# A change to a kernel

A Trainium2 kernel in raw Bass. Each change is traced through the code before it is run; then its result is given, and at the end why.

## The inputs

The reference program's inputs, by name, type and shape:

~~~text
x: float32 [100000, 16]
src: int32 [150000]
dst: int32 [150000]
L0_gnn_W1: float32 [64, 32]
L0_gnn_b1: float32 [64]
L0_gnn_W2: float32 [16, 64]
L0_gnn_b2: float32 [16]
L1_gnn_W_enc0: float32 [16, 128]
L1_gnn_b_enc0: float32 [128]
L1_gnn_W_enc1: float32 [128, 128]
L1_gnn_b_enc1: float32 [128]
L1_gnn_W_conv: float32 [128, 128]
L1_gnn_b_conv: float32 [128]
L1_gnn_ln_g: float32 [128]
L1_gnn_ln_b: float32 [128]
L1_gnn_W_dec0: float32 [128, 128]
L1_gnn_b_dec0: float32 [128]
L1_gnn_W_dec1: float32 [128, 16]
L1_gnn_b_dec1: float32 [16]
~~~

## The kernel

This version passes the check below. Parts that the changes do not touch are left out, as marked.

~~~python
import concourse.bass as bass
from concourse import mybir
from contextlib import ExitStack
F32 = mybir.dt.float32
F16 = mybir.dt.float16
I32 = mybir.dt.int32
ALU = mybir.AluOpType
ACT = mybir.ActivationFunctionType
AX = mybir.AxisListType.X
P = 128
D0 = 16
HID = 64
# ... lines 13 to 16 left out
ET = 8
LN_EPS = 1e-5
FAR = 1 << 20
class Steps:
    def __init__(self, eng, sem):
        self.eng, self.sem, self.base, self.n, self.per = eng, sem, 0, 0, 0
    def begin(self, k):
        if isinstance(k, int) and k == 0:
# ... lines 25 to 33 left out
class Block:
    def __init__(self, i, h, lag):
        back = -((h - lag) // 2)
        self.h = (h - lag) % 2
        self.turn = i - back if isinstance(i, int) else (i + (-back) if back else i)
        self.k = 2 * i + (h - lag)
    def after(self, n):
        return not isinstance(self.k, int) or self.k >= n
def staged(eng, stages, n):
    def at(i, h, wanted):
        for lag, work in stages:
            if wanted(lag):
                work(Block(i, h, lag))
    most = max(lag for lag, _ in stages)
    first = -(-(most + 2) // 2)
    for i in range(min(first, n)):
        for h in range(2):
            at(i, h, lambda lag: 2 * i + h >= lag)
    if n > first:
        with eng.Fori(first, n) as i:
            for h in range(2):
                at(i, h, lambda lag: True)
    for i in range(n, n + (most + 1) // 2):
        for h in range(2):
            at(i, h, lambda lag: 2 * n <= 2 * i + h < 2 * n + lag)
def spread(ap, n):
    return ap.unsqueeze(len(ap.shape)).to_broadcast([*ap.shape, n])
def along(ap, n):
    return ap.unsqueeze(1).to_broadcast([ap.shape[0], n, ap.shape[1]])
def turns(eng, body, n):
    body(0)
    if n > 1:
        with eng.Fori(1, n) as i:
            body(i)
def live_turns(eng, body, more_sb, n):
    more = eng.value_load(more_sb[0:1, 0:1], min_val=0, max_val=n - 1)
    body(0)
    if n > 1:
        with eng.Fori(1, n) as i:
            with eng.If(i <= more):
                body(i)
            eng.nop()
    return more
def wait_apart(eng, sem, value, passed):
    eng.wait_ge(sem, value)
    eng.sem_inc(passed, 1)
def cleared_after(nc, ctx, prefix=""):
    made = []
    def clear():
        nc.clear_and_free_semaphores(made)
        nc.all_engine_barrier()
    ctx.callback(clear)
    def sem(name):
        made.append(nc.alloc_semaphore(prefix + name))
        return made[-1]
    return sem
class Shapes:
    def __init__(self, N, E):
        self.N, self.E = N, E
        unit = 2 * WIDE
        self.S = -(-N // (P * unit)) * unit
        self.NP = P * self.S
        self.PAD = self.NP - 1
        self.TRASH = self.NP
        self.L = -(-E // (P * ET)) * ET
        self.PAIRS = -(-E // (2 * ET * P))
        self.CAP = (self.PAIRS + 1) * 2 * ET * P
        assert N < self.NP and self.S % (2 * SLOTS) == 0 and self.S // 2 <= 512
        assert self.NP + 2 * P < FAR and self.CAP < FAR
def phase_edges(nc, K, z, src, dst, T, x):
    S, L, half = z.S, z.L, z.S // 2
    with ExitStack() as ctx:
        sb = lambda n, s, d: ctx.enter_context(nc.sbuf_tensor(n, s, d))
        sem = lambda n: ctx.enter_context(nc.semaphore(n))
        ends = sb("a_ends", [P, 2, L], I32)
        endf = sb("a_endf", [P, 2, L], F32)
        quo = sb("a_quo", [P, 2, L], F32)
        quo_i = sb("a_quo_i", [P, 2, L], I32)
        tmp = sb("a_tmp", [P, 2, L], F32)
        keys = sb("a_keys", [P, L, 5], F32)
        item = sb("a_item", [P, L, 3], I32)
        kept = sb("a_kept", [P, L], F32)
        rank = sb("a_rank", [P, L], F32)
        onesL = sb("a_onesL", [P, L], F32)
        base = sb("a_base", [P, 4], F32)
        count_f = sb("a_count_f", [P, 2], F32)
        count_i = sb("a_count_i", [P, 2], I32)
        fill = sb("a_fill", [P, 2 * z.CAP // P], I32)
        keyb = [sb(f"a_keyb{h}", [P, ET, 5], F32) for h in range(2)]
# ... lines 123 to 128 stand in the diff
        zero = sb("a_zero", [P, S * D0 // 4], F32)
        zero16 = sb("a_zero16", [P, P], F16)
        ps = [ctx.enter_context(nc.psum_tensor(f"a_ps{j}", [P, 512], F32)) for j in range(6)]
        psb = ctx.enter_context(nc.psum_tensor("a_psb", [P, 4], F32))
        ends_ready = sem("a_ends_ready"); ends_padded = sem("a_ends_padded"); zero_ready = sem("a_zero_ready")
        step = sem("a_step"); totals = sem("a_totals"); bases = sem("a_bases")
        fill_ready = sem("a_fill_ready"); filled = sem("a_filled")
# ... lines 136 to 142 stand in the diff
        block = ctx.enter_context(nc.Block())
        NB = L // ET
        TURN = NB // 2
        full = z.E // L
        rest = z.E - full * L
        nfull = z.N // S
        nrest = z.N - nfull * S
        @block.sync
        def _(sp):
            sp.wait_ge(ends_padded, 1)
            for a, v in enumerate((src, dst)):
                sp.dma_start(ends[0:full, a, :], v[0:full * L].rearrange("(p c) -> p c", c=L)).then_inc(ends_ready, 16)
                sp.dma_start(ends[full:full + 1, a, 0:rest], v[full * L:z.E].rearrange("(p c) -> p c", p=1)).then_inc(ends_ready, 16)
            sp.wait_ge(fill_ready, 1)
            sp.dma_start(T["edges"].rearrange("(p c) w -> p (c w)", p=P), fill[:, :]).then_inc(filled, 16)
            sp.wait_ge(zero_ready, 1)
            for name in ("acc_s", "acc_d"):
                for q in range(4):
                    w = S * D0 // 4
                    sp.dma_start(T[name][0:z.NP, :].rearrange("(p s) f -> p (s f)", s=S)[:, q * w:(q + 1) * w], zero[:, :]).then_inc(zeroed, 16)
                sp.dma_start(T[name][z.NP:z.NP + 2 * P, :].rearrange("(p a) f -> p (a f)", a=2), zero[:, 0:2 * D0]).then_inc(zeroed, 16)
            sp.dma_start(T["acc"][z.NP:z.NP + 2 * P, :].rearrange("(p a) f -> p (a f)", a=2), zero[:, 0:2 * D]).then_inc(zeroed, 16)
            sp.dma_start(T["x"][0:z.N, :], x[:, :]).then_inc(zeroed, 16)
            left = z.NP - z.N
            sp.dma_start(T["x"][z.N:z.NP, :].rearrange("(p c) f -> p (c f)", c=D0), zero[0:left // D0, 0:D0 * D0]).then_inc(zeroed, 16)
            sp.wait_ge(items_ready, 1)
            def body(i):
                for h in range(2):
                    if not isinstance(i, int):
                        sp.wait_ge(self_ready, i * (2 * ET) + (h - 1) * ET)
                    c = (2 * i + h) * ET
                    sp.dma_start(keyb[h][:, :, :], keys[:, bass.ds(c, ET), :]).then_inc(keyb_ready[h], 16)
                    if not isinstance(i, int):
                        sp.wait_ge(packed[h], i * (16 * ET))
                    sp.dma_start(itemb[h][:, :, :], item[:, bass.ds(c, ET), :]).then_inc(itemb_ready[h], 16)
            turns(sp, body, TURN)
            if NB % 2:
                sp.wait_ge(self_ready, (NB - 2) * ET)
                sp.dma_start(keyb[0][:, :, :], keys[:, L - ET:L, :]).then_inc(keyb_ready[0], 16)
                sp.wait_ge(packed[0], TURN * 16 * ET)
                sp.dma_start(itemb[0][:, :, :], item[:, L - ET:L, :]).then_inc(itemb_ready[0], 16)
            sp.wait_ge(attr_ready, 1)
            sp.dma_start(T["attr"].rearrange("(p s) f -> p s f", s=S), attr[:, :, :]).then_inc(stored, 16)
            sp.wait_ge(stored, 16)
            sp.wait_ge(filled, 16)
            sp.wait_ge(zeroed, 16 * 13)
        @block.gpsimd
        def _(pool):
            pool.memset(ends[:, :, :], z.PAD).then_inc(ends_padded, 1)
            pool.memset(fill[:, :], z.PAD).then_inc(fill_ready, 1)
            def scatter(h, n):
                pool.wait_ge(filled, 16)
                wait_apart(pool, itemb_ready[h], n, K["passed"])
                for j in range(ET):
                    pool.indirect_dma_start(
                        T["edges"][:, :], bass.IndirectOffsetOnAxis(ap=itemb[h][:, j, 0:1], axis=0),
                        itemb[h][:, j, 1:3], None, bounds_check=z.CAP - 1, oob_is_err=False,
                    ).then_inc(packed[h], 16)
            def body(i):
                for h in range(2):
                    scatter(h, 16 * (i + 1))
            turns(pool, body, TURN)
            if NB % 2:
                scatter(0, 16 * (TURN + 1))
            pool.wait_ge(packed[0], 16 * ET * ((NB + 1) // 2))
# ... lines 208 to 224 stand in the diff
        @block.vector
        def _(dve):
            v = nc.vector
            st = Steps(dve, step)
            v.memset(zero[:, :], 0.0).then_inc(zero_ready, 1)
            v.memset(onesL[:, :], 1.0)
            st.link(v.memset(zero16[:, :], 0.0))
            dve.wait_ge(ends_ready, 64)
            v.tensor_copy(item[:, :, 1:3].rearrange("p c a -> p a c"), ends[:, :, :])
            st.link(v.tensor_copy(endf[:, :, :], ends[:, :, :]))
            st.link(v.tensor_scalar(quo[:, :, :], endf[:, :, :], 1.0 / S, None, ALU.mult))
            st.link(v.tensor_copy(quo_i[:, :, :], quo[:, :, :]))
            st.link(v.tensor_copy(quo[:, :, :], quo_i[:, :, :]))
            st.link(v.scalar_tensor_tensor(tmp[:, :, :], quo[:, :, :], -float(S), endf[:, :, :], ALU.mult, ALU.add))
            st.link(v.tensor_scalar(tmp[:, :, :], tmp[:, :, :], 0.0, None, ALU.is_lt))
            st.link(v.tensor_tensor(quo[:, :, :], quo[:, :, :], tmp[:, :, :], ALU.subtract))
            st.link(v.scalar_tensor_tensor(tmp[:, :, :], quo[:, :, :], -float(S), endf[:, :, :], ALU.mult, ALU.add))
            st.link(v.tensor_scalar(tmp[:, :, :], tmp[:, :, :], float(S), None, ALU.is_ge))
# ... lines 243 to 249 stand in the diff
            st.link(v.tensor_copy(count_f[:, 0:1], rank[:, L - 1:L]))
            v.tensor_copy(count_f[:, 1:2], rank[:, L - 1:L]).then_inc(totals, 1)
            dve.wait_ge(bases, 1)
            st.link(v.tensor_copy(base[:, 0:2], psb[:, 0:2]))
            st.link(v.tensor_scalar(rank[:, :], rank[:, :], base[:, 0:1], -1.0, ALU.add, ALU.add))
            st.link(v.scalar_tensor_tensor(rank[:, :], keys[:, :, 4], float(FAR), rank[:, :], ALU.mult, ALU.add))
            st.link(v.tensor_copy(item[:, :, 0], rank[:, :]))
            both = 2 * ET * P
            st.link(v.tensor_scalar(base[:, 2:3], base[:, 1:2], -1.0, 0.0, ALU.add, ALU.max))
            st.link(v.tensor_copy(count_i[:, 0:1], base[:, 2:3]))
            st.link(v.tensor_scalar(K["more"][:, :], count_i[:, 0:1], both.bit_length() - 1, None, ALU.logical_shift_right))
            v.tensor_copy(count_i[:, 1:2], K["more"][:, :]).then_inc(items_ready, 1)
            def hot(h, n, first):
                dve.wait_ge(keyb_ready[h], n)
                for j in range(ET):
                    q = j % 2
                    if not (first and h == 0 and j < 2):
# ... lines 267 to 273 stand in the diff
                for h in range(2):
                    hot(h, 16 * (i + 1), isinstance(i, int))
            turns(dve, body, TURN)
            if NB % 2:
                hot.base = TURN * 2 * ET
                hot(0, 16 * (TURN + 1), False)
            dve.wait_ge(hist_done, 1)
            for k in range(3):
                for q in range(2):
                    last = v.tensor_copy(hist[:, k, q * half:(q + 1) * half], ps[2 * k + q][:, 0:half])
            st.link(last)
            st.link(v.tensor_tensor(root[:, 0, :], hist[:, 0, :], hist[:, 1, :], ALU.add))
            v.tensor_scalar(root[:, 0, :], root[:, 0, :], 1e-5, None, ALU.max)
            v.tensor_scalar(root[:, 1, :], hist[:, 1, :], 1.0, None, ALU.add).then_inc(deg_ready, 1)
            dve.wait_ge(roots, 1)
            st.link(v.reciprocal(root[:, :, :], root[:, :, :]))
            v.tensor_copy(attr[:, :, 0:2].rearrange("p s a -> p a s"), root[:, :, :])
            v.tensor_scalar(hist[:, 0, :], hist[:, 2, :], 2.0, None, ALU.mult)
            st.link(v.tensor_scalar(hist[:, 1, :], hist[:, 2, :], 1.0, None, ALU.add))
            st.link(v.tensor_tensor(hist[:, 0:2, :], hist[:, 0:2, :], root[:, :, :], ALU.mult))
            v.tensor_tensor(attr[:, :, 2:4].rearrange("p s a -> p a s"), hist[:, 0:2, :], root[:, :, :], ALU.mult).then_inc(attr_ready, 1)
        @block.tensor
        def _(pe):
            t = nc.tensor
            pe.wait_ge(totals, 1)
            t.matmul(psb[:, 0:1], K["before"][:, :], count_f[:, 0:1], start=True, stop=True)
            t.matmul(psb[:, 1:2], K["ones"][:, :], count_f[:, 1:2], start=True, stop=True).then_inc(bases, 1)
            for j in range(6):
                t.matmul(ps[j][:, 0:half], zero16[:, :], K["iota"][:, 0:half], start=True, stop=False)
# ... lines 303 to 310 stand in the diff
                                        hot_slot[q][:, slot, w * half:(w + 1) * half], start=False, stop=False)
                last.then_inc(hot_used, 1)
            def body(i):
                for j in range(2 * ET):
                    add(i * (2 * ET) + j + 1, j)
            turns(pe, body, TURN)
            if NB % 2:
                for j in range(ET):
                    add(TURN * 2 * ET + j + 1, j)
            for j in range(6):
                last = t.matmul(ps[j][:, 0:half], zero16[:, :], K["iota"][:, 0:half], start=False, stop=True)
            last.then_inc(hist_done, 1)
def phase_constants(nc, K, z, w):
    with ExitStack() as ctx:
        sb = lambda n, s, d: ctx.enter_context(nc.sbuf_tensor(n, s, d))
        sem = cleared_after(nc, ctx)
        wide = sb("c_wide", [P, max(z.S, P)], I32)
        diff = sb("c_diff", [P, P], I32)
        chan = sb("c_chan", [P, ET], I32)
        patterns = sem("c_patterns"); cleared = sem("c_cleared"); loaded = sem("c_loaded")
        made = sem("c_made")
        block = ctx.enter_context(nc.Block())
        @block.gpsimd
        def _(pool):
            pool.iota(wide[:, :], [[1, max(z.S, P)]], base=0, channel_multiplier=0)
            pool.iota(diff[:, :], [[1, P]], base=0, channel_multiplier=-1)
            pool.iota(chan[:, :], [[0, ET // 2], [P, 2]], base=z.TRASH, channel_multiplier=1).then_inc(patterns, 1)
        @block.vector
        def _(dve):
            v = nc.vector
            for name in ("w_ref", "w_ref_out", "w_self_a", "w_self_b", "w_enc0"):
                last = v.memset(K[name][...], 0.0)
            last.then_inc(cleared, 1)
            v.memset(K["ones"][:, :], 1.0)
            v.memset(K["eps"][:, :], LN_EPS)
            dve.wait_ge(patterns, 1)
            v.tensor_copy(K["iota"][:, :], wide[:, :])
            v.tensor_copy(K["trash"][:, :], chan[:, :])
            v.tensor_scalar(K["ident"][:, :], diff[:, :], 0.0, None, ALU.is_equal)
            v.tensor_scalar(K["earlier"][:, :], diff[:, :], 0.0, None, ALU.is_lt)
            v.tensor_scalar(K["before"][:, :], diff[:, :], 0.0, None, ALU.is_gt).then_inc(made, 1)
        @block.sync
        def _(sp):
            n = 0
            def load(out, in_):
                sp.dma_start(out, in_, allow_slow_non_contiguous=True).then_inc(loaded, 16)
            sp.wait_ge(cleared, 1)
            own = w["L0_gnn_W1"][:, 0:D0].rearrange("m k -> k m")
            other = w["L0_gnn_W1"][:, D0:2 * D0].rearrange("m k -> k m")
            W2T = w["L0_gnn_W2"].rearrange("o h -> h o")
            load(K["w_ref"][0:D0, 0:HID], own)
            load(K["w_ref"][0:D0, HID:P], other)
            load(K["w_ref"][TW:TW + D0, 0:HID], other)
            load(K["w_ref"][TW:TW + D0, HID:P], own)
            load(K["w_ref_out"][0:HID, 0:D0], W2T)
            load(K["w_ref_out"][HID:P, D0:2 * D0], W2T)
            n += 6
            for j in range(SLOTS):
                rows = slice(D0 * j, D0 * (j + 1))
                cols = slice(HID * (j % 2), HID * (j % 2 + 1))
                load(K["w_self_a"][rows, j // 2, cols], own)
                load(K["w_self_b"][rows, j // 2, cols], other)
                load(K["w_enc0"][rows, j, :], w["L1_gnn_W_enc0"])
                n += 3
            for a in range(2):
                load(K["b_ref"][HID * a:HID * (a + 1), :], w["L0_gnn_b1"].rearrange("(m a) -> m a", a=1))
                load(K["b_ref_out"][:, D0 * a:D0 * (a + 1)], w["L0_gnn_b2"].partition_broadcast(P))
                n += 2
            for name in ("enc1", "conv", "dec0", "dec1"):
                load(K["w_" + name][:, :], w["L1_gnn_W_" + name])
                n += 1
            for name, col in (("b_enc0", "b_enc0"), ("b_dec0", "b_dec0"), ("b_enc1", "b_enc1_col"),
                              ("ln_g", "ln_g_col"), ("ln_b", "ln_b_col")):
                load(K[col][:, :], w["L1_gnn_" + name].rearrange("(m a) -> m a", a=1))
                n += 1
            for name in ("b_enc1", "b_conv", "b_dec1", "ln_g", "ln_b"):
                load(K[name][:, :], w["L1_gnn_" + name].partition_broadcast(P))
                n += 1
            sp.wait_ge(loaded, 16 * n)
def normalise(v, st, act_turn, x, sums, centred, square, out, width, n):
# ... lines 391 to 399 left out
def phase_rows(nc, K, z, T):
    S, W = z.S, WIDE
    with ExitStack() as ctx:
        sb = lambda n, s, d: ctx.enter_context(nc.sbuf_tensor(n, s, d))
        sem = cleared_after(nc, ctx)
# ... lines 405 to 413 left out
        block = ctx.enter_context(nc.Block())
        TURN = S // (2 * W)
        slots = lambda t, k: t[0:z.NP, :].rearrange("(p s) f -> p s f", s=S)[:, bass.ds(k * W, W), :]
        @block.sync
        def _(sp):
            def body(i):
                for h in range(2):
                    if not isinstance(i, int):
# ... lines 422 to 426 left out
        def _(dve):
            v = nc.vector
            st = Steps(dve, step)
            def body(i):
                st.begin(i)
                for h in range(2):
                    dve.wait_ge(loaded[h], 32 * i + 32)
                    if not isinstance(i, int):
# ... lines 435 to 440 left out
        def _(act):
            def body(i):
                for h in range(2):
                    act.wait_ge(var_ready, 2 * i + h + 1)
                    nc.scalar.activation(sums[:, 3, :], sums[:, 2, :], ACT.Sqrt, bias=K["eps"][:, 0:1],
                                         scale=1.0 / D0).then_inc(root_ready, 1)
# ... lines 447 to 451 left out
def phase_reflect_edges(nc, K, z, T):
    B = ET * P
    with ExitStack() as ctx:
        sb = lambda n, s, d: ctx.enter_context(nc.sbuf_tensor(n, s, d))
        sem = lambda n: ctx.enter_context(nc.semaphore(n))
# ... lines 457 to 465 left out
        first = sb("r_first", [P, 2, ET], F32)
# ... lines 467 to 490 left out
        block = ctx.enter_context(nc.Block())
        rows_of = lambda t, k: t[bass.ds(k * B, B), :].rearrange("(p j) w -> p j w", j=ET)
        @block.sync
        def _(sp):
            def body(i):
                for h in range(2):
                    if not isinstance(i, int):
# ... lines 498 to 538 left out
        def _(pe):
            t = nc.tensor
            def body(i):
                for h in range(2):
                    k = 2 * i + h
                    pe.wait_ge(endf_ready, k + 1)
                    for a in range(2):
                        if not (isinstance(i, int) and h == 0 and a == 0):
# ... lines 547 to 572 left out
        def _(act):
            def body(i):
                for h in range(2):
# ... lines 576 to 579 left out
                    nc.scalar.activation(hid[:, :, :], psH[:, :, :], ACT.Relu, bias=K["b_ref"][:, 0:1]).then_inc(hid_ready, 1)
# ... lines 581 to 586 left out
        def _(dve):
            v = nc.vector
            st = Steps(dve, step)
            def body(i):
                st.begin(i)
                for h in range(2):
                    k = 2 * i + h
                    dve.wait_ge(ends_ready[h], 16 * (i + 1))
                    if not isinstance(i, int):
# ... lines 596 to 600 left out
                    for a in range(2):
                        dve.wait_ge(row_numbers, 2 * k + a + 1)
                        v.tensor_tensor(same[:, a, :, :], psR[:, :, :], spread(endf[:, :, a], P), ALU.is_equal)
                        even = psR[:, :, :].rearrange("p (u q) n -> p u q n", q=2)[:, :, 0, :]
                        odd = endf[:, :, :].rearrange("p (u q) a -> p u q a", q=2)[:, :, 1, a]
                        v.tensor_tensor(cross[:, a, :, :], even, spread(odd, P), ALU.is_equal).then_inc(numbers_used, 1)
# ... lines 607 to 609 left out
                        st.link(v.tensor_reduce(first[:, a, :], early[:, :, :], AX, ALU.max))
                        late = first[:, a, :].rearrange("p (u q) -> p u q", q=2)[:, :, 1]
                        st.link(v.tensor_tensor(late, late, met[:, :], ALU.max))
                    st.link(v.tensor_scalar(first[:, :, :], first[:, :, :], -1.0, 1.0, ALU.mult, ALU.add))
# ... lines 614 to 616 left out
                    st.link(v.tensor_tensor(offset[:, :, :], offset[:, :, :], first[:, :, :], ALU.mult))
# ... lines 618 to 626 left out
                    bias = along(K["b_ref_out"][:, :], ET).rearrange("p j (a f) -> p j a f", a=2)
                    st.link(v.tensor_tensor(vec[:, :, :, :], psV[:, :, :].rearrange("p j (a f) -> p j a f", a=2), bias, ALU.add))
# ... lines 629 to 649 left out
def phase_reflect_nodes(nc, K, z, T):
    S, W, G = z.S, WIDE, WIDE // SLOTS
    with ExitStack() as ctx:
        sb = lambda n, s, d: ctx.enter_context(nc.sbuf_tensor(n, s, d))
        sem = cleared_after(nc, ctx)
# ... lines 655 to 679 left out
        block = ctx.enter_context(nc.Block())
        TURN = S // (2 * W)
# ... lines 682 to 733 left out
        def _(act):
            def serve(b):
                act.wait_ge(hT_ps, b.k + 1)
                nc.scalar.activation(hT[:, :, :], psT[:, 0:G, :], ACT.Copy).then_inc(hT_ready, 1)
                for g in range(G):
# ... lines 739 to 742 left out
                    nc.scalar.activation(hid[q][:, :, :], psH[q][:, :, :], ACT.Relu, bias=K["b_ref"][:, 0:1]).then_inc(hid_ready, 1)
            def root(b):
                act.wait_ge(var_ready, b.k + 1)
                nc.scalar.activation(sums[b.h][:, 3, :], sums[b.h][:, 2, :], ACT.Sqrt, bias=K["eps"][:, 0:1], scale=1.0 / D0).then_inc(root_ready, 1)
            staged(act, [(0, serve), (1, root)], TURN)
        @block.vector
        def _(dve):
# ... lines 750 to 752 left out
            bias = K["b_ref_out"][:, 0:D0]
            def reflect(b):
# ... lines 755 to 759 left out
                v.tensor_tensor(vec[:, :, :], psV[h][:, 0:W, :], along(bias, W), ALU.add).then_inc(vec_used, 1)
# ... lines 761 to 794 left out
        sem = cleared_after(nc, ctx)
# ... lines 796 to 801 left out
        block = ctx.enter_context(nc.Block())
# ... lines 803 to 821 left out
def phase_encode(nc, K, z, T):
    S, W = z.S, SLOTS
    with ExitStack() as ctx:
        sb = lambda n, s, d: ctx.enter_context(nc.sbuf_tensor(n, s, d))
        sem = cleared_after(nc, ctx)
# ... lines 827 to 845 left out
        block = ctx.enter_context(nc.Block())
        TURN = S // (2 * W)
# ... lines 848 to 899 left out
        def _(act):
# ... lines 901 to 905 left out
            def relu(b):
                if b.after(2):
                    act.wait_ge(feat_ps, b.k + (-1))
                for q in range(2):
                    act.wait_ge(hid_ps, b.k * 2 + (q + 1))
                    part = slice(q * W // 2, (q + 1) * W // 2)
                    nc.scalar.activation(hid[b.h][:, part, :], psH[:, part, :], ACT.Relu, bias=K["b_enc0"][:, 0:1]).then_inc(hid_ready, 1)
# ... lines 913 to 941 left out
def phase_spread(nc, K, z, T, layer):
    B = ET * P
    c = f"s{layer}_"
    with ExitStack() as ctx:
        sb = lambda n, s, d: ctx.enter_context(nc.sbuf_tensor(c + n, s, d))
        sem = lambda n: ctx.enter_context(nc.semaphore(c + n))
# ... lines 948 to 960 left out
        block = ctx.enter_context(nc.Block())
        rows_of = lambda t, k: t[bass.ds(k * B, B), :].rearrange("(p j) w -> p j w", j=ET)
        @block.sync
        def _(sp):
            def load_ends(i, h):
                sp.dma_start(ends[h][:, :, :], rows_of(T["edges"], 2 * i + h)).then_inc(ends_ready[h], 16)
            def body(i):
                if isinstance(i, int):
                    load_ends(0, 0)
                    load_ends(0, 1)
                for h in range(2):
                    if not isinstance(i, int):
# ... lines 973 to 1013 left out
        def _(pe):
            t = nc.tensor
            def body(i):
                for h in range(2):
                    k = 2 * i + h
                    pe.wait_ge(plan_ready[h], 16 * (i + 1))
                    if not (isinstance(i, int) and h == 0):
# ... lines 1021 to 1026 left out
                    if not (isinstance(i, int) and h == 0):
# ... lines 1028 to 1035 left out
        def _(dve):
            v = nc.vector
            def body(i):
                for h in range(2):
                    k = 2 * i + h
                    dve.wait_ge(numbers, k + 1)
                    if not (isinstance(i, int) and h == 0):
                        dve.wait_ge(sum_ps, k)
                    for j in range(ET):
                        last = v.tensor_scalar(same[:, j, :], psR[:, j, :], plan[h][:, j, 1:2], plan[h][:, j, 2:3], ALU.is_equal, ALU.mult)
                        if j % 2:
                            last = v.tensor_scalar(cross[:, j // 2, :], psR[:, j - 1, :], plan[h][:, j, 1:2], plan[h][:, j, 2:3], ALU.is_equal, ALU.mult)
# ... lines 1048 to 1050 left out
        def _(act):
            def body(i):
                for h in range(2):
                    k = 2 * i + h
                    if not isinstance(i, int):
# ... lines 1056 to 1059 left out
def phase_convolve(nc, K, z, T, layer, decode):
    S, W = z.S, SLOTS
    c = f"v{layer}_"
    with ExitStack() as ctx:
        sb = lambda n, s, d: ctx.enter_context(nc.sbuf_tensor(c + n, s, d))
        sem = cleared_after(nc, ctx, c)
# ... lines 1066 to 1097 left out
        block = ctx.enter_context(nc.Block())
        TURN = S // (2 * W)
# ... lines 1100 to 1132 left out
        def _(dve):
# ... lines 1134 to 1169 left out
            else:
# ... lines 1171 to 1180 left out
                def scale(b):
# ... lines 1182 to 1187 left out
                staged(dve, [(1, scales), (2, affine), (0, statistics), (3, scale)], TURN)
        @block.scalar
        def _(act):
            def root(b):
                act.wait_ge(var_ready, b.k + 1)
                nc.scalar.activation(mean[b.h][:, 4, :], mean[b.h][:, 3, :], ACT.Sqrt, bias=K["eps"][:, 0:1]).then_inc(root_ready, 1)
            def apply(b):
# ... lines 1195 to 1198 left out
                for j in range(W):
                    last = nc.scalar.activation(norm[h][:, j, :], acc[h][:, j, :], ACT.Identity, bias=mn[:, 1, j:j + 1], scale=mn[:, 5, j:j + 1])
# ... lines 1201 to 1206 left out
            if decode:
                def relu(b):
# ... lines 1209 to 1211 left out
                    nc.scalar.activation(hid[b.h][:, :, :], psD[b.h][:, :, :], ACT.Relu, bias=K["b_dec_n"][:, 0:1]).then_inc(hid_ready, 1)
# ... lines 1213 to 1279 left out
def gnn_kernel(nc, x, src, dst, w, out, stop=99):
# ... lines 1281 to 1292 left out
    with ExitStack() as ctx:
        K = {name: ctx.enter_context(nc.sbuf_tensor("k_" + name, shape, dt)) for name, shape, dt in (
            ("iota", [P, max(z.S, P)], F16), ("ident", [P, P], F32), ("earlier", [P, P], F32),
# ... lines 1296 to 1345 left out
~~~

## The check

Each version is built for the chip and then run in the instruction-level simulator with its race detector on. The run must end, and the outputs must be finite and agree with the reference within bounds. A version can fail by a data race, a semaphore race, a deadlock, NaN or inf, wrong values, a read of memory that it has not written, or a refusal by the build. The simulator fills memory that was never written with NaN and refuses most reads of bytes that still belong to an earlier tile.

## Change 1, to the kernel above

~~~diff
--- before.py
+++ after.py
@@ -123,6 +123,7 @@
         itemb = [sb(f"a_itemb{h}", [P, ET, 3], I32) for h in range(2)]
         hot_slot = [sb(f"a_hot_slot{h}", [P, 2, S], F16) for h in range(2)]
         hot_part = [sb(f"a_hot_part{h}", [P, 3, P], F16) for h in range(2)]
+        away = [sb(f"a_away{h}", [P, P], F16) for h in range(2)]
         hist = sb("a_hist", [P, 3, S], F32)
         attr = sb("a_attr", [P, S, 4], F32)
         root = sb("a_root", [P, 2, S], F32)
@@ -136,7 +137,7 @@
         items_ready = sem("a_items_ready")
         keyb_ready = [sem(f"a_keyb_ready{h}") for h in range(2)]
         itemb_ready = [sem(f"a_itemb_ready{h}") for h in range(2)]
-        hot_ready = sem("a_hot_ready"); self_ready = sem("a_self_ready"); hot_used = sem("a_hot_used")
+        hot_ready = sem("a_hot_ready"); self_ready = sem("a_self_ready"); away_ready = sem("a_away_ready"); hot_used = sem("a_hot_used")
         packed = [sem(f"a_packed{h}") for h in range(2)]
         hist_done = sem("a_hist_done"); roots = sem("a_roots"); deg_ready = sem("a_deg_ready")
         attr_ready = sem("a_attr_ready"); stored = sem("a_stored"); zeroed = sem("a_zeroed")
@@ -208,17 +209,28 @@
             pool.wait_ge(packed[1], 16 * ET * (NB // 2))
         @block.scalar
         def _(act):
+            def far(h, j, n, block, first):
+                if j == 0:
+                    act.wait_ge(keyb_ready[h], block)
+                if not (first and h == 0 and j < 2):
+                    act.wait_ge(hot_used, n - 2)
+                nc.scalar.activation(away[j % 2][:, :], K["iota"][:, 0:P], ACT.Abs, bias=keyb[h][:, j, 2:3]).then_inc(away_ready, 1)
             def mark(n, h, j):
+                act.wait_ge(away_ready, n)
+                nc.scalar.activation(hot_part[j % 2][:, 0, :], away[j % 2][:, :], ACT.Relu, bias=1.0, scale=-1.0)
                 act.wait_ge(hot_ready, n)
                 nc.scalar.activation(hot_part[j % 2][:, 2, :], hot_part[j % 2][:, 1, :], ACT.Copy,
                                      scale=keyb[h][:, j, 4:5]).then_inc(self_ready, 1)
             def body(i):
                 for h in range(2):
                     for j in range(ET):
-                        mark(i * (2 * ET) + (h * ET + j + 1), h, j)
+                        n = i * (2 * ET) + (h * ET + j + 1)
+                        far(h, j, n, 16 * (i + 1), isinstance(i, int))
+                        mark(n, h, j)
             turns(act, body, TURN)
             if NB % 2:
                 for j in range(ET):
+                    far(0, j, TURN * 2 * ET + j + 1, 16 * (TURN + 1), False)
                     mark(TURN * 2 * ET + j + 1, 0, j)
             act.wait_ge(deg_ready, 1)
             nc.scalar.activation(root[:, :, :], root[:, :, :], ACT.Sqrt).then_inc(roots, 1)
@@ -243,7 +255,8 @@
             st.link(v.tensor_tensor(quo[:, :, :], quo[:, :, :], tmp[:, :, :], ALU.add))
             st.link(v.scalar_tensor_tensor(tmp[:, :, :], quo[:, :, :], -float(S), endf[:, :, :], ALU.mult, ALU.add))
             v.tensor_copy(keys[:, :, 0:2].rearrange("p c a -> p a c"), tmp[:, :, :])
-            v.tensor_copy(keys[:, :, 2:4].rearrange("p c a -> p a c"), quo[:, :, :])
+            v.tensor_scalar(keys[:, :, 2], quo[:, 0, :], -1.0, None, ALU.mult)
+            v.tensor_copy(keys[:, :, 3], quo[:, 1, :])
             st.link(v.tensor_tensor(kept[:, :], endf[:, 0, :], endf[:, 1, :], ALU.not_equal))
             v.tensor_scalar(keys[:, :, 4], kept[:, :], -1.0, 1.0, ALU.mult, ALU.add)
             st.link(v.tensor_tensor_scan(rank[:, :], onesL[:, :], kept[:, :], 0.0, ALU.mult, ALU.add))
@@ -267,7 +280,6 @@
                         dve.wait_ge(hot_used, hot.base + ET * h + j - 1)
                     v.tensor_scalar(hot_slot[q][:, 0, :], K["iota"][:, 0:S], keyb[h][:, j, 0:1], None, ALU.is_equal)
                     v.tensor_scalar(hot_slot[q][:, 1, :], K["iota"][:, 0:S], keyb[h][:, j, 1:2], None, ALU.is_equal)
-                    v.tensor_scalar(hot_part[q][:, 0, :], K["iota"][:, 0:P], keyb[h][:, j, 2:3], None, ALU.is_equal)
                     v.tensor_scalar(hot_part[q][:, 1, :], K["iota"][:, 0:P], keyb[h][:, j, 3:4], None, ALU.is_equal).then_inc(hot_ready, 1)
             def body(i):
                 hot.base = i * (2 * ET)
@@ -303,8 +315,8 @@
             def add(n, j):
                 q = j % 2
                 pe.wait_ge(hot_ready, n)
-                for k, (part, slot) in enumerate(((0, 0), (1, 1), (2, 1))):
-                    if k == 2:
+                for k, part, slot in ((1, 1, 1), (0, 0, 0), (2, 2, 1)):
+                    if k == 0:
                         pe.wait_ge(self_ready, n)
                     for w in range(2):
                         last = t.matmul(ps[2 * k + w][:, 0:half], hot_part[q][:, part, :],
~~~

### Trace

1. The diff, hunk by hunk.
 - New SBUF buffers `away[0..1]`, [128,128] F16, 256 bytes per partition each.
 - New semaphore `away_ready`.
 - ScalarE gains `far` (Abs of `iota` plus bias `keyb[h][:, j, 2:3]` into `away`). `mark` gains a Relu into `hot_part[q][:, 0, :]`, and the loops call both.
 - VectorE writes `keys[:, :, 2]` as minus `quo[:, 0, :]`, and `keys[:, :, 3]` as a copy.
 - VectorE loses the one-hot write of `hot_part[q][:, 0, :]`.
 - TensorE's `add` takes k in order 1, 0, 2, and `self_ready` is now waited at k == 0.

2. Arithmetic. Is the one-hot still the same? Old: 1 where iota equals quo, else 0. New: column 2 holds -quo in F32, so Abs gives |iota - quo|, an integer from 0 to 127, exact in F16. Relu of (-1)·away + 1 gives 1 at distance 0, 0 at distance 1, and 0 for the negative inputs beyond. With quo = 0 the bias is -0.0, and iota + -0.0 is iota. The PAD edge has quo 127 and is covered by iota columns 0 to 127. Values agree exactly; the Trainium skill's ScalarE page puts relu and abs in its 1-ULP budget and in every table set.

3. Who else reads `keys` column 2 or `keyb` column 2? The printed uses are `keys[:, :, 4]` in rank, columns 0, 1, 3 in `hot`, and 4 in `mark`. Only `far` reads column 2. Both new key writes read `quo`, whose last write is `st.link`ed with later links between; the writes precede `items_ready` on VectorE, as the old copy did. Column 3 receives `quo[:, 1, :]`, what the old rearranged copy gave. Shapes [P,L] match.

4. Does `far` read `keyb[h]` before the DMA lands? For j == 0 it waits `keyb_ready[h] >= 16*(i+1)`: trip 0 is 16 for h = 0 and 16 for h = 1; trip 1 is 32 each. The tail waits 16*(TURN+1) on h = 0, equal to VectorE's own tail wait. Later j share the block.

5. Can SP overwrite `keyb[h]` while `far` reads it? In trip 1, h = 0, SP waits `self_ready >= 16 - 8 = 8`. Item 8's increment sits on the Copy of `mark(8)`, issued after `away_ready >= 8`, so all eight `far` reads have completed. For h = 1 the wait is 16, which covers items 9 to 16. In trip 2, h = 0, it is 24: items 17 to 24. Tail, NB = 2T+1: (2T-1)*8 = 16T-8, exactly the last item of `keyb[0]` in trip T-1. VectorE's reads of the block precede `hot_ready`, which precedes `self_ready`. The same chain keeps the next `keyb_ready[h]` increments behind both engines' waits, so the semaphore count cannot be met by the next load.

6. `away` on ScalarE. Read after write: `far(n)` increments `away_ready`, and the Relu waits for n. The one producer is ScalarE itself, item n+1's `far` is issued after `mark(n)`, so the count is exactly n. Write after read: `away[q]` is written again by `far(n+2)`, which waits `hot_used >= n`. TensorE raises that after `self_ready >= n`, attached to the Copy behind Relu n on a queue which the Trainium skill calls strict FIFO. Item 3: `far` waits `hot_used >= 1`; item 9 (h = 1, j = 0) waits 7; item 17 (trip 1) waits 15. Items 1 and 2 skip, and both buffers are fresh. Closed.

7. `hot_part[q][:, 0, :]` now has ScalarE as writer. Could TensorE still be reading item n-2? The Relu of n follows `far(n)` on the same queue, which waited `hot_used >= n-2`; that increment rides the last matmul of the item, k = 2, w = 1, and MATMULs complete in program order. Items 1 and 2 have no predecessor. VectorE's write of part 1 is to different bytes, and its own `hot_used` wait stays above the slot writes.

8. Does TensorE read part 0 before the Relu is done? In `add(n, j)` the order is k = 1 (part 1, slot 1, after `hot_ready >= n`), then k = 0 behind `self_ready >= n`, then k = 2 behind the same wait. `self_ready` n follows Relu n and Copy n. Part 1 and both slots come from VectorE before `hot_ready` n. Banks: k = 1 uses ps[2], ps[3]; k = 0 uses ps[0], ps[1]; k = 2 uses ps[4], ps[5]. Part/slot pairs are (1,1), (0,0), (2,1), the old mapping. The opening start=True matmuls in all six banks are untouched, so reordering the sums loses nothing, and the sums are small integers.

9. Deadlock? ScalarE's item n needs `hot_used` n-2, which needs `self_ready` n-2 and `hot_ready` n-2, both earlier. VectorE's item n needs `hot_used` n-2 only. In the first trip SP sends both `keyb` loads without a wait; in trip 1 it waits for 8, then for packed counts served by gpsimd, which has no new dependency. `mark(n)` waits `hot_ready` n, and VectorE does not wait for ScalarE at n. At the end, `hist_done` needs the last `hot_used` producers, all issued. No cycle.

10. Legality. Both activations are SBUF to SBUF, with F16 in and out and an F32 [P,1] bias for `far`. The Relu's bias 1.0 and scale -1.0 are immediates, which the Trainium skill allows for ScalarE; whether the builder makes a constant for 1.0 is not shown. `n - 2` on a loop expression has the same shape as VectorE's `hot.base + ET * h + j - 1`. The parameter named `block` shadows only inside `far`. `iota` is at least 128 wide and TensorE already reads it in this phase. Growth is 512 bytes per partition, and one semaphore.

11. Weighing. The riskiest new access is ScalarE's write of `hot_part[q][:, 0, :]` beneath TensorE's reads; `act.wait_ge(hot_used, n - 2)` closes it on one side and the moved `self_ready` wait on the other. What remains is a small doubt over the build's handling of the float bias. The forecast is a pass.

Verdict before the run: it passes the check (chance of passing: 88 in 100).

### Result

The version passed the check.

## Why change 1 passed

A near version failed with a data race:

~~~text
RaceCondition: Single-core race (core 0)
READ(a_hot_part0) without proper synchronization with prior op WRITE(a_hot_part0) which is Activation instruction #2, but this READ is only synchronized with Activation instructions through #0.
Prior Instruction I-397 : ACT Activation wait:S[a_away_ready]>=1 out=[dt.float16@a_hot_part0_set:[[384, 128], [1, 128]]] in=[dt.float16@a_away0_set:[[128, 128], [1, 128]], 1, -1, 0] func=ActivationFunctionType.Relu 
[cut]
~~~

From that version to this one:

~~~diff
--- before.py
+++ after.py
@@ -316,6 +316,6 @@
                 q = j % 2
                 pe.wait_ge(hot_ready, n)
-                for k, (part, slot) in enumerate(((0, 0), (1, 1), (2, 1))):
-                    if k == 2:
+                for k, part, slot in ((1, 1, 1), (0, 0, 0), (2, 2, 1)):
+                    if k == 0:
                         pe.wait_ge(self_ready, n)
                     for w in range(2):
~~~

The place that could most easily break is the new producer of `hot_part[q][:, 0, :]`. Before the change VectorE wrote it ahead of `hot_ready`. Now ScalarE writes it with the Relu in `mark`, and that Relu carries no increment of its own. The first increment behind it is `self_ready` on the Copy, so `hot_ready` says nothing about part 0.

In this version TensorE takes k in the order `((1, 1, 1), (0, 0, 0), (2, 2, 1))` and waits `pe.wait_ge(self_ready, n)` at `if k == 0:`, before the first matmul that reads part 0. The Copy follows the Relu on ScalarE's queue, so its increment covers both; the Trainium skill calls that queue strict FIFO.

The near version kept the order 0, 1, 2 with the wait at `if k == 2:`. Its k = 0 matmul read part 0 after `hot_ready` alone. The message names that pair: the READ of `a_hot_part0` against I-397, the Relu that waits `a_away_ready` >= 1. It is Activation instruction #2, and the read is synchronized with Activation only through #0. The deciding rule, that with no barrier between, a read of another engine's write needs a wait which covers its producer, comes from the message and the code.

On a chip. No chip run of this version is shown, and a pass in the simulator leaves that open.

The trace in hindsight. The forecast was right. Step 8 decided it: part 0 is read only behind `self_ready >= n`, which follows Relu n and Copy n. Step 7 covers the reverse direction through `hot_used`. Step 3 is false in "The printed uses are `keys[:, :, 4]` in rank": SP also reads all five columns into `keyb` by `keys[:, bass.ds(c, ET), :]`, and the tail reads `keys[:, L - ET:L, :]`; both stand behind `items_ready`. Step 9 is false in "VectorE's item n needs `hot_used` n-2 only": it also needs `keyb_ready[h]`, by `dve.wait_ge(keyb_ready[h], n)`. Neither changes the outcome. The result settles step 10's doubt over the Relu's float bias: the build accepted it.

To carry over. When one part of a shared operand buffer moves to another engine, check that, with no barrier between, each consumer's first read of that part stands behind a wait which covers the new write, such as one on a semaphore raised by the new write itself or by a later compute instruction of the engine that makes it, and not behind the old producer's alone.
